# A change to a kernel

A Trainium2 kernel in Tile for eight cores. Each change is traced through the code before it is run; then its result is given, and at the end why.

## The inputs

From the reference program:

~~~python
kernel_name = 'mk_hybrid_d1_jaxref_r8_0824bc'
~~~

The reference program's inputs, by name, type and shape, before any split over the cores:

~~~text
L0_attn_a_x: bfloat16 [1, 1024, 512]
L0_attn_a_wq: bfloat16 [512, 512]
L0_attn_a_wk: bfloat16 [512, 512]
L0_attn_a_wv: bfloat16 [512, 512]
L0_attn_a_wo: bfloat16 [512, 512]
L0_attn_b_Wq: bfloat16 [4096, 512]
L0_attn_b_Wk: bfloat16 [1024, 512]
L0_attn_b_Wv: bfloat16 [1024, 512]
L0_attn_b_Wo: bfloat16 [512, 4096]
L0_attn_b_q_norm_w: bfloat16 [128]
L0_attn_b_k_norm_w: bfloat16 [128]
L0_ffn_W_base: bfloat16 [512, 512]
L0_ffn_b_base: bfloat16 [512]
L0_ffn_W_router: bfloat16 [8, 512]
L0_ffn_lora_A: bfloat16 [8, 16, 512]
L0_ffn_lora_B: bfloat16 [8, 512, 16]
~~~

## The kernel

This version passes the check below.

~~~python
import math
import ml_dtypes
import numpy as np
import concourse.bass as bass
from concourse import mybir
BF = mybir.dt.bfloat16
F32 = mybir.dt.float32
AF = mybir.ActivationFunctionType
AX = mybir.AxisListType
OP = mybir.AluOpType
G8 = [list(range(8))]
ALL = ("core_a", "core_b", "hbm")
NEG = -1e30
def input_shard_spec():
    return {
        "L0_attn_a_wq": (ALL, None),
        "L0_attn_a_wk": (ALL, None),
        "L0_attn_a_wv": (ALL, None),
        "L0_attn_b_Wq": (ALL, None),
        "L0_attn_b_Wk": (ALL, None),
        "L0_attn_b_Wv": (ALL, None),
        "L0_attn_b_Wo": (None, ALL),
    }
def _tables():
    t = np.arange(1024, dtype=np.float64).reshape(8, 128).T
    trig = np.concatenate([np.cos(t), np.sin(t)], axis=1).astype(np.float32)
    u = np.arange(1024)[None, :] - 896 - np.arange(128)[:, None]
    rel = np.where(u <= 0, -u.astype(np.float32), np.float32(-NEG)).astype(np.float32)
    d = np.arange(1024)[None, :] - np.arange(128)[:, None]
    relk = np.where(d >= 0, -d.astype(np.float32), np.float32(NEG)).astype(np.float32)
    start = 2 ** (-(2 ** (-(math.log2(32) - 3))))
    sl = np.array([start * start**i for i in range(32)], dtype=np.float32)
    slopes = np.broadcast_to(sl.reshape(8, 1, 4), (8, 128, 4)).copy()
    i = np.arange(128)
    mask_q = np.where(i[None, :] <= i[:, None], 0.0, NEG).astype(np.float32)
    bsel = np.zeros((128, 240), dtype=np.float32)
    bsel[i, 112 + i % 16] = 1.0
    packed = np.concatenate([np.eye(128, dtype=np.float32), mask_q, mask_q.T, (i[:, None] <= i[None, :]).astype(np.float32), bsel], axis=1).astype(ml_dtypes.bfloat16)
    return trig, rel, relk, slopes, packed
def kernel(tc, ins, outs):
    nc = tc.nc
    out = outs[0]
    trig_np, rel_np, relk_np, slopes_np, packed_np = _tables()
    trig_d = nc.inline_tensor(trig_np, name="trig")
    rel_d = nc.inline_tensor(rel_np, name="rel")
    relk_d = nc.inline_tensor(relk_np, name="relk")
    slopes_d = nc.inline_tensor(slopes_np, name="slopes")
    packed_d = nc.inline_tensor(packed_np, name="packed")
    from contextlib import ExitStack
    with ExitStack() as es:
        es.enter_context(tc.manual_schedule(engines={mybir.EngineType.SP}))
        cst = es.enter_context(tc.sbuf_pool(name="cst", bufs=1))
        wrk = es.enter_context(tc.sbuf_pool(name="wrk", bufs=2))
        phase = {}
        def open_psum(name, nbig, nmid, nmisc):
            if phase:
                phase["es"].close()
            phase["es"] = ExitStack()
            phase["ps"] = phase["es"].enter_context(tc.psum_pool(name=name, bufs=1))
            phase["n"] = (nbig, nmid, nmisc)
            phase["id"] = name
            es.push(lambda *a, e=phase["es"]: e.close() if phase.get("es") is e else None)
        def big():
            return phase["ps"].tile([128, 1024], F32, name="big" + phase["id"], tag="big", bufs=phase["n"][0])
        def mid(shape, dt):
            return phase["ps"].tile(shape, dt, name="mid" + phase["id"], tag="mid", bufs=phase["n"][1])
        def misc(shape, dt):
            return phase["ps"].tile(shape, dt, name="misc" + phase["id"], tag="misc", bufs=phase["n"][2])
        open_psum("pa", 1, 3, 3)
        x_in = ins["L0_attn_a_x"][0]
        xn = cst.tile([128, 8, 512], BF, name="xn")
        packb = cst.tile([128, 752], BF, name="packb")
        wqk = cst.tile([128, 512], BF, name="wqk")
        wv = cst.tile([64, 512], BF, name="wv")
        trig = cst.tile([128, 2, 8], F32, name="trig_s")
        nc.sync.dma_start(out=xn[:, 0, :], in_=x_in[0:128])
        nc.scalar.dma_start(out=packb[:, 0:512], in_=packed_d[:, 0:512])
        nc.sync.dma_start(out=wqk[0:64], in_=ins["L0_attn_a_wq"][:, :])
        nc.scalar.dma_start(out=wqk[64:128], in_=ins["L0_attn_a_wk"][:, :])
        nc.sync.dma_start(out=wv[:], in_=ins["L0_attn_a_wv"][:, :])
        nc.scalar.dma_start(out=trig[:].rearrange("p a b -> p (a b)"), in_=trig_d[:, :])
        nc.sync.dma_start(out=xn[:, 1, :], in_=x_in[128:256])
        nc.sync.dma_start(out=xn[:, 2:4, :], in_=x_in[256:512].rearrange("(j p) c -> p j c", p=128))
        nc.sync.dma_start(out=xn[:, 4:8, :], in_=x_in[512:1024].rearrange("(j p) c -> p j c", p=128))
        xT = cst.tile([128, 4, 1024], BF, name="xT")
        for c in range(4):
            nc.sync.dma_start_transpose(out=xT[:, c, 512:1024], in_=x_in[512:1024, 128 * c:128 * c + 128])
        def weight_T(name, src, rows=512):
            t = cst.tile([128, 4, rows], BF, name=name)
            for c in range(4):
                nc.sync.dma_start_transpose(out=t[:, c, :], in_=src[:, 128 * c:128 * c + 128])
            return t
        relk = cst.tile([128, 1024], F32, name="relk_s")
        nc.sync.dma_start(out=relk[:], in_=relk_d[:, :])
        pid = nc.sync.partition_id()
        slope = cst.tile([128, 4], F32, name="slope")
        nc.sync.dma_start(out=slope[:], in_=slopes_d[bass.ds(pid, 1), :, :].rearrange("o p f -> (o p) f"))
        woT = weight_T("woT", ins["L0_attn_a_wo"])
        wbT = weight_T("wbT", ins["L0_ffn_W_base"])
        wqT = weight_T("wqT", ins["L0_attn_b_Wq"])
        wobT = weight_T("wobT", ins["L0_attn_b_Wo"])
        nc.sync.dma_start(out=packb[:, 512:752], in_=packed_d[:, 512:752])
        la_n = cst.tile([128, 512], BF, name="la_n")
        nc.sync.dma_start(out=la_n[:], in_=ins["L0_ffn_lora_A"][:, :, :].rearrange("e r d -> (e r) d"))
        wr_n = cst.tile([8, 512], BF, name="wr_n")
        nc.sync.dma_start(out=wr_n[:], in_=ins["L0_ffn_W_router"][:, :])
        lb_n = cst.tile([128, 8, 4, 16], BF, name="lb_n")
        nc.sync.dma_start(out=lb_n[:].rearrange("p e a r -> p (e a) r"), in_=ins["L0_ffn_lora_B"][:, :, :].rearrange("e (a p) r -> p (e a) r", p=128))
        wkv_n = cst.tile([128, 2, 512], BF, name="wkv_n")
        nc.sync.dma_start(out=wkv_n[:, 0, :], in_=ins["L0_attn_b_Wk"][:, :])
        nc.sync.dma_start(out=wkv_n[:, 1, :], in_=ins["L0_attn_b_Wv"][:, :])
        bb = cst.tile([1, 512], BF, name="bb")
        nc.sync.dma_start(out=bb[:], in_=ins["L0_ffn_b_base"][:].unsqueeze(0))
        nw = cst.tile([128, 2], BF, name="nw")
        nc.sync.dma_start(out=nw[:, 0:1], in_=ins["L0_attn_b_q_norm_w"][:].unsqueeze(1))
        nc.sync.dma_start(out=nw[:, 1:2], in_=ins["L0_attn_b_k_norm_w"][:].unsqueeze(1))
        rel = cst.tile([128, 1024], F32, name="rel_s")
        nc.sync.dma_start(out=rel[:], in_=rel_d[:, :])
        XR = cst.tile([128, 512], BF, name="XR")
        x_rows = x_in.rearrange("(j r p) f -> r j p f", j=8, r=8)[bass.ds(pid, 1)]
        for j in range(8):
            nc.sync.dma_start(out=XR[16 * j:16 * j + 16], in_=x_rows[0, j])
        ident = packb[:, 0:128]
        mask_q = packb[:, 128:256]
        mask_k = packb[:, 256:384]
        tri = packb[:, 384:512]
        bsel = packb[:, 512:752]
        mhalf = cst.tile([128, 8], F32, name="mhalf")
        nc.vector.memset(mhalf[:], -0.5)
        phalf = cst.tile([128, 4], F32, name="phalf")
        nc.vector.memset(phalf[:], 0.5)
        ones = cst.tile([128, 128], BF, name="ones")
        nc.vector.memset(ones[:], 1.0)
        wsc = cst.tile([128, 1], F32, name="wsc")
        nc.vector.memset(wsc[0:64], 0.25)
        nc.vector.memset(wsc[64:128], 1.0)
        mask_k4 = cst.tile([128, 4, 128], BF, name="mask_k4")
        stage = cst.tile([128, 8, 640], BF, name="stage")
        vaug = cst.tile([128, 8, 4, 17], BF, name="vaug")
        qst = stage[:].rearrange("p j (h x) -> p j h x", x=160)
        kst = stage[:, :, 512:640].rearrange("p j (h x) -> p j h x", x=32)
        nc.vector.memset(stage[:, 0:5, :], 0.0)
        nc.vector.memset(kst[:, 0:5, :, 16], 1.0)
        nc.gpsimd.memset(stage[:, 5:8, :], 0.0)
        nc.gpsimd.memset(kst[:, 5:8, :, 16], 1.0)
        nc.gpsimd.memset(vaug[:], 1.0)
        def evict(dst, src, eng):
            if eng == "a":
                nc.scalar.copy(dst, src)
            else:
                nc.vector.tensor_copy(dst, src)
        def transpose4(dst, src_of, eng, rows=128, n=4):
            pt = misc([128, n, 128], BF)
            for i in range(n):
                nc.tensor.transpose(pt[:, i, 0:rows], src_of(i), ident[0:rows, 0:rows])
            evict(dst, pt[:, :, 0:rows], eng)
        def merge_lists(*lists):
            items = []
            for n, (steps, lo, hi) in enumerate(lists):
                for i, f in enumerate(steps):
                    items.append((lo + (hi - lo) * (i + 0.5) / len(steps), n, i, f))
            items.sort(key=lambda e: e[:3])
            return [e[3] for e in items]
        def run(steps):
            for f in steps:
                f()
        wsum = cst.tile([128, 2], F32, name="wsum")
        wscr = cst.tile([64, 512], BF, name="wscr")
        wng = cst.tile([128, 2], F32, name="wng")
        wqk_c = cst.tile([128, 512], BF, name="wqk_c")
        wv_c = cst.tile([64, 512], BF, name="wv_c")
        wqkvT = cst.tile([128, 4, 192], BF, name="wqkvT")
        FAST = 4
        rst = cst.tile([128, 8], F32, name="rst")
        cs8 = cst.tile([128, 8, 2], F32, name="cs8")
        KT = cst.tile([128, 1024], BF, name="KT")
        Qz = cst.tile([128, 8, 4, 128], BF, name="Qz")
        sums_a = cst.tile([128, 8, 4], F32, name="sums_a")
        Oa = cst.tile([128, 8, 64], BF, name="Oa")
        R1 = cst.tile([128, 8, 64], BF, name="R1")
        ve8 = cst.tile([128, 8], F32, name="ve8")
        def stats(j):
            st = wrk.tile([128, 6], F32, name="bnst", tag="bnst")
            mv = wrk.tile([128, 2], F32, name="bnmv", tag="bnmv")
            nc.vector.bn_stats(st[:], xn[:, j, :])
            nc.vector.bn_aggr(mv[:], st[:])
            nc.vector.tensor_scalar(ve8[:, j:j + 1], mv[:, 1:2], 1e-5, None, OP.add)
        def rstds(j0, j1):
            nc.gpsimd.tensor_tensor(rst[:, j0:j1], ve8[:, j0:j1], mhalf[:, 0:j1 - j0], OP.pow)
            return nc.vector.tensor_mul(cs8[:, j0:j1, :].rearrange("p j i -> p i j"), trig[:, :, j0:j1], rst[:, j0:j1].unsqueeze(1).to_broadcast([128, 2, j1 - j0]))
        def xpose(j, eng):
            transpose4(xT[:, :, 128 * j:128 * j + 128], lambda i: xn[:, j, 128 * i:128 * i + 128], eng)
        proj_act = [None]
        def proj(j):
            pq = misc([128, 192], F32)
            for c in range(4):
                nc.tensor.matmul(pq[:], lhsT=xT[:, c, 128 * j:128 * j + 128], rhs=wqkvT[:, c, :], start=c == 0, stop=c == 3)
            A = wrk.tile([128, 8, 8, 2], F32, name="ropeA", tag="ropeA", bufs=3)
            B = wrk.tile([128, 8, 8, 2], F32, name="ropeB", tag="ropeB", bufs=3)
            nc.scalar.activation(A[:].rearrange("p a b c -> p (a b c)"), pq[:, 0:128], AF.Copy, scale=cs8[:, j, 0:1])
            nc.scalar.activation(B[:].rearrange("p a b c -> p (a b c)"), pq[:, 0:128], AF.Copy, scale=cs8[:, j, 1:2])
            proj_act[0] = nc.scalar.activation(vaug[:, j, :, 0:16], pq[:, 128:192].rearrange("p (h d) -> p h d", h=4), AF.Copy, scale=rst[:, j:j + 1])
            for g, dst in ((4, kst), (0, qst)):
                eng = nc.vector if g and j > 4 else nc.gpsimd
                eng.tensor_tensor(dst[:, j, :, 0:8], A[:, g:g + 4, :, 0], B[:, g:g + 4, :, 1], OP.subtract)
                eng.tensor_tensor(dst[:, j, :, 8:16], A[:, g:g + 4, :, 1], B[:, g:g + 4, :, 0], OP.add)
        def flip_k(j):
            pt = misc([128, 128], BF)
            nc.tensor.transpose(pt[:], stage[:, j, 512:640], ident)
            nc.vector.tensor_copy(KT[:, 128 * j:128 * j + 128], pt[:])
        def flip_q(j):
            pt = misc([128, 4, 128], BF)
            for h in range(4):
                nc.tensor.transpose(pt[:, h, :], stage[:, j, 128 * h:128 * h + 128], ident)
            nc.vector.tensor_copy(Qz[:, j], pt[:])
        n2q = cst.tile([128, 4, 4], F32, name="n2q")
        n2k = cst.tile([128, 8, 4], F32, name="n2k")
        k2 = cst.tile([128, 4], BF, name="k2")
        km = cst.tile([4, 1], F32, name="km")
        dg = cst.tile([4, 4], F32, name="dg")
        onesf = cst.tile([4, 128], F32, name="onesf")
        nc.vector.memset(onesf[:], 1.0)
        c2 = cst.tile([128, 4, 4], F32, name="c2")
        cb = cst.tile([128, 4, 4], F32, name="cb")
        def norms_k(j0, j1):
            n = j1 - j0
            sq = wrk.tile([128, n, 4, 16], BF, name="sqk", tag="sqk")
            nc.vector.tensor_tensor(sq[:], kst[:, j0:j1, :, 0:16], kst[:, j0:j1, :, 0:16], OP.mult)
            nc.vector.reduce_sum(n2k[:, j0:j1, :], sq[:], axis=AX.X)
        def norms_q(j):
            sq = wrk.tile([128, 4, 16], BF, name="sqq", tag="sqq")
            nc.vector.tensor_tensor(sq[:], qst[:, j, :, 0:16], qst[:, j, :, 0:16], OP.mult)
            nc.vector.reduce_sum(n2q[:, j - 4, :], sq[:], axis=AX.X)
            nc.vector.tensor_scalar(n2q[:, j - 4, :], n2q[:, j - 4, :], 1e-12, None, OP.add)
            pool_last[0] = nc.gpsimd.tensor_tensor(c2[:, j - 4, :], n2q[:, j - 4, :], phalf[:], OP.pow)
        def kmax():
            nc.vector.reduce_max(k2[:], n2k[:].rearrange("p j h -> p h j"), axis=AX.X)
            pt = misc([4, 128], BF)
            nc.tensor.transpose(pt[:], k2[:], ident)
            nc.vector.reduce_max(km[:], pt[:], axis=AX.X)
            nc.vector.tensor_scalar(km[:], km[:], 1.0404, 1e-12, OP.mult, OP.add)
            pool_last[0] = nc.gpsimd.tensor_tensor(kmr[:], km[:], phalf[0:4, 0:1], OP.pow)
        sc3 = cst.tile([128, 3, 4, 4], F32, name="sc3")
        smx = cst.tile([128, 4, 4], F32, name="smx")
        def samples_a():
            for n, kk in enumerate((kst[:, 4:8, :, 0:16], kst[:, 0:1, :, 0:16].to_broadcast([128, 4, 4, 16]), kst[:, 1:2, :, 0:16].to_broadcast([128, 4, 4, 16]))):
                sq = wrk.tile([128, 4, 4, 16], BF, name="sqs", tag="sqs", bufs=2)
                nc.vector.tensor_tensor(sq[:], qst[:, 4:8, :, 0:16], kk, OP.mult)
                nc.vector.reduce_sum(sc3[:, n], sq[:], axis=AX.X)
            nc.vector.tensor_tensor(smx[:], sc3[:, 0], sc3[:, 1], OP.max)
            nc.vector.tensor_tensor(smx[:], smx[:], sc3[:, 2], OP.max)
        pool_last = [None]
        kmr = cst.tile([4, 1], F32, name="kmr")
        def bound_a():
            nc.vector.tensor_scalar(dg[:], ident[0:4, 0:4], kmr[:], None, OP.mult)
            kb = misc([128, 4], F32)
            nc.tensor.matmul(kb[:], lhsT=onesf[:], rhs=dg[:], start=True, stop=True)
            nc.vector.tensor_tensor(cb[:], c2[:], kb[:].unsqueeze(1).to_broadcast([128, 4, 4]), OP.mult)
            nc.vector.tensor_scalar(qst[:, 4:8, :, 16], cb[:], -1.0, 74.0, OP.mult, OP.add)
        def max_pass_a(j):
            n = (j + 1) * 128
            steps = []
            def pair(hp):
                S = big()
                for i in range(2):
                    nc.tensor.matmul(S[:, 512 * i:512 * i + n], lhsT=Qz[:, j, hp + i, :], rhs=KT[:, 0:n], start=True, stop=True)
                    nc.tensor.matmul(S[:, 512 * i + n - 128:512 * i + n], lhsT=ident, rhs=mask_q, start=False, stop=True, skip_group_check=True)
                nc.vector.reduce_max(qst[:, j, hp:hp + 2, 16], S[:].rearrange("p (a b) -> p a b", a=2)[:, :, 0:n], axis=AX.X, negate=True)
            def single(h):
                S = big()
                nc.tensor.matmul(S[:, 512:n], lhsT=Qz[:, j, h, :], rhs=KT[:, 512:n], start=True, stop=True)
                nc.tensor.matmul(S[:, n - 128:n], lhsT=ident, rhs=mask_q, start=False, stop=True, skip_group_check=True)
                nc.tensor.matmul(S[:, 0:512], lhsT=Qz[:, j, h, :], rhs=KT[:, 0:512], start=True, stop=True)
                nc.vector.reduce_max(qst[:, j, h, 16:17], S[:, 0:n], axis=AX.X, negate=True)
            if j < 4:
                steps += [lambda: pair(0), lambda: pair(2)]
            else:
                steps += [(lambda h=h: single(h)) for h in range(4)]
            steps.append(lambda: flip_q(j))
            return steps
        last_act = [None]
        last_pe = [None]
        last_dve = [None]
        def exp_pass_a(j, exact):
            box = {}
            def group(kb):
                if "PT" not in box:
                    box["PT"] = wrk.tile([128, 8, 4, 128], BF, name="PTa", tag="PT")
                PT = box["PT"]
                S = mid([128, 4, 128], F32)
                last_pe[0] = nc.tensor.matmul(S[:].rearrange("p a b -> p (a b)"), lhsT=KT[:, 128 * kb:128 * kb + 128], rhs=Qz[:, j].rearrange("p a b -> p (a b)"), start=True, stop=True)
                if kb == j and exact:
                    nc.tensor.matmul(S[:].rearrange("p a b -> p (a b)"), lhsT=ident, rhs=mask_k4[:].rearrange("p a b -> p (a b)"), start=False, stop=True, skip_group_check=True)
                last_act[0] = nc.scalar.activation(PT[:, kb], S[:], AF.Exp)
                if kb == j and not exact:
                    last_dve[0] = nc.vector.scalar_tensor_tensor(PT[:, kb], PT[:, kb], 3e38, tri.unsqueeze(1).to_broadcast([128, 4, 128]), OP.min, OP.mult)
            def pv(hs):
                if hs[0] == 0:
                    box["O"] = misc([128, 4, 17], F32)
                O = box["O"]
                for h in hs:
                    for kb in range(j + 1):
                        nc.tensor.matmul(O[:, h, :], lhsT=box["PT"][:, kb, h, :], rhs=vaug[:, kb, h, :], start=kb == 0, stop=kb == j)
            def norm():
                O = box["O"]
                nc.vector.tensor_scalar(sums_a[:, j, :], O[:, :, 16], 1e-37, None, OP.max)
                rec = wrk.tile([128, 4], F32, name="reca", tag="reca")
                nc.vector.reciprocal(rec[:], sums_a[:, j, :])
                nc.vector.tensor_mul(Oa[:, j, :].rearrange("p (h d) -> p h d", h=4), O[:, :, 0:16], rec[:].unsqueeze(2).to_broadcast([128, 4, 16]))
            order = [j] + list(range(j))
            return [(lambda kb=kb: group(kb)) for kb in order], [lambda: pv([0, 1]), lambda: pv([2, 3]), norm]
        stats(0)
        c0 = rstds(0, 1)
        xpose(0, "a")
        nc.vector.reduce_sum(wsum[:, 0:1], wqk[:], axis=AX.X)
        nc.scalar.activation(wscr[:], wv[:], AF.Copy, accum_out=wsum[0:64, 1:2])
        nc.vector.tensor_scalar(wng[:, 0:1], wsum[:, 0:1], -1.0 / 512, None, OP.mult)
        wc = nc.vector.tensor_scalar(wqk_c[:], wqk[:], wng[:, 0:1], wsc[:], OP.add, OP.mult)
        transpose4(wqkvT[:, :, 0:128], lambda i: wqk_c[:, 128 * i:128 * i + 128], "v")
        nc.vector.tensor_scalar(wng[0:64, 1:2], wsum[0:64, 1:2], -1.0 / 512, None, OP.mult)
        wvc = nc.vector.tensor_scalar(wv_c[:], wv[:], wng[0:64, 1:2], None, OP.add)
        transpose4(wqkvT[:, :, 128:192], lambda i: wv_c[:, 128 * i:128 * i + 128], "v", rows=64)
        with tc.issue_after(wvc.ins):
            stats(1)
            stats(2)
        nc.gpsimd.tensor_copy(mask_k4[:], mask_k.unsqueeze(1).to_broadcast([128, 4, 128]))
        c1 = rstds(1, 3)
        xpose(1, "a")
        proj(0)
        xpose(2, "a")
        proj(1)
        with tc.issue_after(c1.ins):
            stats(3)
            stats(4)
        c2_ = rstds(3, 5)
        with tc.issue_after(c1.ins):
            xpose(3, "v")
        flip_k(0)
        flip_q(0)
        proj(2)
        with tc.issue_after(c2_.ins):
            stats(5)
            stats(6)
            stats(7)
        rstds(5, 8)
        xs = {}
        tl = {}
        for j in range(8):
            xs[j], tl[j] = exp_pass_a(j, j < FAST)
        m = [max_pass_a(j) for j in range(4)]
        proj(3)
        flip_k(1)
        proj(4)
        m[0][0]()
        m[0][1]()
        flip_k(2)
        proj(5)
        flip_q(0)
        flip_q(1)
        proj(6)
        flip_k(3)
        norms_k(0, 4)
        xs[0][0]()
        norms_q(4)
        proj(7)
        flip_k(4)
        flip_k(5)
        norms_q(5)
        flip_k(6)
        flip_k(7)
        norms_k(4, 8)
        kmax()
        with tc.issue_after(pool_last[0].ins):
            norms_q(6)
            norms_q(7)
        decay = cst.tile([128, 8, 4, 128], BF, name="decay")
        def make_decay(h):
            nc.scalar.activation(decay[:, :, h, :], relk[:].rearrange("p (a b) -> p a b", a=8), AF.Exp, scale=slope[:, h:h + 1])
        with tc.issue_after(proj_act[0].ins):
            for h in range(4):
                make_decay(h)
        m[1][0]()
        m[1][1]()
        flip_q(2)
        bound_a()
        samples_a()
        flip_q(1)
        nc.vector.tensor_tensor(smx[:], smx[:], cb[:], OP.subtract)
        smin = cst.tile([128, 1], F32, name="smin")
        nc.vector.tensor_reduce(smin[:], smx[:].rearrange("p a b -> p (a b)"), axis=AX.X, op=OP.min)
        sbad = cst.tile([128, 1], BF, name="sbad")
        nc.vector.tensor_scalar(sbad[:], smin[:], -144.0, None, OP.is_lt)
        bad_ps = misc([1, 1], F32)
        nc.tensor.matmul(bad_ps[:], lhsT=sbad[:], rhs=ones[:, 0:1], start=True, stop=True)
        flag_a = cst.tile([1, 1], mybir.dt.int32, name="flag_a")
        nc.vector.tensor_scalar(flag_a[:], bad_ps[:], 0.5, None, OP.is_gt)
        run(xs[1])
        run(tl[0])
        bad_a = nc.values_load(flag_a[0:1, 0:1], min_val=0, max_val=1)
        with tc.If(bad_a > 0):
            for j in range(FAST, 8):
                nc.vector.memset(qst[:, j, :, 16:17], 0.0)
                flip_q(j)
                run(max_pass_a(j)[:-1])
        flip_q(4)
        flip_q(5)
        run(merge_lists((xs[4], 0.0, 1.0), (tl[1] + [m[2][0], m[2][1]], 0.0, 0.8)))
        flip_q(2)
        flip_q(3)
        run(merge_lists((xs[5], 0.0, 1.0), (tl[4] + [m[3][0], lambda: flip_q(6), m[3][1]], 0.1, 1.0)))
        run(merge_lists((xs[2], 0.0, 1.0), (tl[5], 0.0, 1.0)))
        flip_q(3)
        run(merge_lists((xs[3], 0.0, 1.0), (tl[2] + [lambda: flip_q(7)], 0.1, 0.9)))
        run(merge_lists((xs[6], 0.0, 1.0), (tl[3], 0.1, 0.9)))
        fx = [last_pe[0].ins, last_dve[0].ins]
        arT = cst.tile([128, 4, 136], BF, name="arT")
        lbc = cst.tile([128, 4, 8, 16], BF, name="lbc")
        lbT = cst.tile([128, 512], BF, name="lbT")
        wkvT = cst.tile([128, 4, 256], BF, name="wkvT")
        bbc = cst.tile([128, 512], F32, name="bbc")
        wqk_s = cst.tile([128, 1], F32, name="wqk_s")
        def prep_bbc():
            bbp = misc([128, 512], F32)
            nc.tensor.matmul(bbp[:], lhsT=ones[0:1, :], rhs=bb[:], start=True, stop=True)
            nc.vector.tensor_copy(bbc[:], bbp[:])
        def prep_w():
            nc.vector.tensor_mul(wqk_s[:], nw[:, 0:1], nw[:, 1:2])
            nc.vector.tensor_scalar(wqk_s[:], wqk_s[:], 1.0 / math.sqrt(128.0), None, OP.mult)
        prep = [
            lambda: transpose4(arT[:, :, 0:128], lambda i: la_n[:, 128 * i:128 * i + 128], "v"),
            lambda: transpose4(arT[:, :, 128:136], lambda i: wr_n[:, 128 * i:128 * i + 128], "v", rows=8),
            lambda: nc.vector.tensor_copy(lbc[:], lb_n[:].rearrange("p e a r -> p a e r")),
            lambda: transpose4(lbT[:].rearrange("p (a b) -> p a b", a=4), lambda i: lbc[:, i].rearrange("p e r -> p (e r)"), "v"),
            lambda: transpose4(wkvT[:, :, 0:128], lambda c: wkv_n[:, 0, 128 * c:128 * c + 128], "v"),
            lambda: transpose4(wkvT[:, :, 128:256], lambda c: wkv_n[:, 1, 128 * c:128 * c + 128], "v"),
            prep_bbc,
            prep_w,
        ]
        guard = [woT, wbT, wqT, wobT]
        gscr = cst.tile([128, 4], BF, name="gscr")
        with tc.issue_after(nc.gpsimd.tensor_copy(gscr[:], Oa[:, 4, 0:4]).ins):
            for i, t in enumerate(guard):
                guard_last = nc.gpsimd.tensor_copy(R1[:, 0, 4 * i:4 * i + 4], t[:, :, 0])
        with tc.collective(replica_groups=G8, shared_outs=[R1[:]], sems=1) as cc:
            tot = 0
            def send(j):
                return cc.remote_dma_broadcast_einops(R1[16 * j:16 * j + 16], Oa[:, j, :], remote_sem=cc.sems[0], rearrange="R (S p) f -> S p R f")
            for j in range(6):
                tot += send(j)
            with tc.issue_after(fx[0]), tc.issue_after(fx[1]):
                run(merge_lists((xs[7], 0.0, 1.0), (tl[6], 0.1, 0.7), (prep, 0.3, 0.95)))
            tot += send(6)
            run(tl[7])
            last_act_fence = last_act[0].ins
            tot += send(7)
            cc.wait_inc(cc.sems[0], tot, acquire=[R1[:]])
        open_psum("pb", 0, 5, 3)
        def centre(x, sm, out):
            mn = wrk.tile([128, 1], F32, name="mn", tag="mn")
            nc.vector.tensor_scalar(mn[:], sm[:], -1.0 / 512, None, OP.mult)
            scr = wrk.tile([128, 512], BF, name="scr", tag="scr")
            vs = wrk.tile([128, 1], F32, name="vs", tag="vs")
            nc.scalar.activation(scr[:], x[:], AF.Square, bias=mn[:], accum_out=vs[:])
            if out is not None:
                nc.vector.tensor_scalar(out[:], x[:], mn[:], None, OP.add)
            ve = wrk.tile([128, 1], F32, name="ve", tag="ve")
            nc.vector.tensor_scalar(ve[:], vs[:], 1.0 / 512, 1e-5, OP.mult, OP.add)
            rs = wrk.tile([128, 1], F32, name="rs", tag="rs")
            nc.gpsimd.tensor_tensor(rs[:], ve[:], mhalf[:, 0:1], OP.pow)
            return mn, rs
        def flip4(dst, src):
            for i, eng in ((0, "v"), (2, "a")):
                pt = misc([128, 2, 128], BF)
                for k in range(2):
                    nc.tensor.transpose(pt[:, k, :], src[:, 128 * (i + k):128 * (i + k) + 128], ident)
                evict(dst[:, i:i + 2, :], pt[:], eng)
        def ffn(x, sm, dst, dsum):
            xc = wrk.tile([128, 512], BF, name="xc", tag="xh")
            mn = wrk.tile([128, 1], F32, name="mn", tag="mn")
            nc.vector.tensor_scalar(mn[:], sm[:], -1.0 / 512, None, OP.mult)
            nc.vector.tensor_scalar(xc[:], x[:], mn[:], None, OP.add)
            scr = wrk.tile([128, 512], BF, name="scr", tag="scr")
            vs = wrk.tile([128, 1], F32, name="vs", tag="vs")
            nc.scalar.activation(scr[:], x[:], AF.Square, bias=mn[:], accum_out=vs[:])
            xcT = wrk.tile([128, 4, 128], BF, name="xcT", tag="xcT")
            flip4(xcT[:], xc)
            ve = wrk.tile([128, 1], F32, name="ve", tag="ve")
            nc.vector.tensor_scalar(ve[:], vs[:], 1.0 / 512, 1e-5, OP.mult, OP.add)
            rs = wrk.tile([128, 1], F32, name="rs", tag="rs")
            nc.gpsimd.tensor_tensor(rs[:], ve[:], mhalf[:, 0:1], OP.pow)
            xb = wrk.tile([128, 512], F32, name="xb", tag="xb")
            nc.gpsimd.tensor_tensor(xb[:], x[:], bbc[:], OP.add)
            hr = mid([128, 136], F32)
            for c in range(4):
                nc.tensor.matmul(hr[:], lhsT=xcT[:, c, :], rhs=arT[:, c, :], start=c == 0, stop=c == 3)
            y = mid([128, 512], F32)
            for c in range(4):
                nc.tensor.matmul(y[:], lhsT=xcT[:, c, :], rhs=wbT[:, c, :], start=c == 0, stop=False)
            mx = wrk.tile([128, 8], F32, name="mx", tag="mx")
            nc.vector.max(mx[:], hr[:, 128:136])
            ts = wrk.tile([128, 1], F32, name="ts", tag="ts")
            nc.vector.scalar_tensor_tensor(ts[:], mx[:, 0:1], mx[:, 1:2], rs[:], OP.add, OP.mult)
            nb = wrk.tile([128, 1], F32, name="nb", tag="nb")
            nc.vector.tensor_scalar(nb[:], ts[:], -0.5, None, OP.mult)
            th = wrk.tile([128, 8], F32, name="th", tag="th")
            nc.scalar.activation(th[:], hr[:, 128:136], AF.Tanh, scale=rs[:], bias=nb[:])
            sel = wrk.tile([128, 8], F32, name="sel", tag="sel")
            nc.vector.tensor_scalar(sel[:], hr[:, 128:136], mx[:, 1:2], None, OP.is_ge)
            gate = wrk.tile([128, 8], F32, name="gate", tag="gate")
            nc.vector.scalar_tensor_tensor(gate[:], th[:], 1.0, sel[:], OP.add, OP.mult)
            hg = wrk.tile([128, 8, 16], BF, name="hg", tag="hg")
            nc.vector.tensor_mul(hg[:], hr[:, 0:128].rearrange("p (e r) -> p e r", e=8), gate[:].unsqueeze(2).to_broadcast([128, 8, 16]))
            hT = wrk.tile([128, 1, 128], BF, name="hT", tag="hT")
            transpose4(hT[:], lambda i: hg[:].rearrange("p e r -> p (e r)"), "v", n=1)
            nc.tensor.matmul(y[:], lhsT=hT[:, 0, :], rhs=lbT[:], start=False, stop=True)
            if dsum is None:
                nc.vector.scalar_tensor_tensor(dst, y[:], rs[:], xb[:], OP.mult, OP.add)
            else:
                nc.vector.scalar_tensor_tensor(dst, y[:], rs[:], xb[:], OP.mult, OP.add, accum_out=dsum)
        aT = cst.tile([128, 4, 128], BF, name="aT")
        R1f = R1[:].rearrange("p a b -> p (a b)")
        flip4(aT[:], R1f)
        y = mid([128, 512], F32)
        for c in range(4):
            nc.tensor.matmul(y[:], lhsT=aT[:, c, :], rhs=woT[:, c, :], start=c == 0, stop=c == 3)
        x1 = cst.tile([128, 512], F32, name="x1")
        sm1 = cst.tile([128, 1], F32, name="sm1")
        nc.vector.scalar_tensor_tensor(x1[:], y[:], 1.0, XR[:], OP.mult, OP.add, accum_out=sm1[:])
        x2 = cst.tile([128, 512], F32, name="x2")
        sm2 = cst.tile([128, 1], F32, name="sm2")
        ffn(x1, sm1, x2[:], sm2[:])
        pay2 = cst.tile([128, 4, 128], BF, name="pay2")
        mn, rs = centre(x2, sm2, None)
        xh = wrk.tile([128, 512], BF, name="xh", tag="xh")
        nc.vector.tensor_scalar(xh[:], x2[:], mn[:], rs[:], OP.add, OP.mult)
        flip4(pay2[:], xh)
        XT = cst.tile([128, 8, 512], BF, name="XT")
        with tc.collective(replica_groups=G8, shared_outs=[XT[:]], sems=1) as cc:
            n = cc.remote_dma_broadcast_einops(XT[:], pay2[:].rearrange("p a b -> p (a b)"), remote_sem=cc.sems[0], repeat="R p f -> S p R f")
            cc.wait_inc(cc.sems[0], n, acquire=[XT[:]])
        XTv = XT[:].rearrange("c r (k j p) -> c k j r p", k=4, j=8)
        QB = cst.tile([128, 8, 4, 128], BF, name="QB")
        KB = cst.tile([128, 1024], BF, name="KB")
        VB = cst.tile([128, 8, 129], BF, name="VB")
        Ob = cst.tile([128, 8, 512], BF, name="Ob")
        R3 = cst.tile([128, 8, 512], BF, name="R3")
        km2 = cst.tile([128, 8], F32, name="km2")
        kbd = cst.tile([128, 8], F32, name="kbd")
        shift = cst.tile([128, 8], F32, name="shift")
        gate_b = cst.tile([128, 1], F32, name="gate_b")
        flag = cst.tile([1, 1], mybir.dt.int32, name="flag")
        nc.gpsimd.memset(VB[:, :, 128:129], 1.0)
        with tc.issue_after(guard_last.ins):
            nc.gpsimd.memset(Ob[:], 0.0)
        def project_b(j):
            box = {}
            def mm():
                xj = wrk.tile([128, 4, 128], BF, name="xj", tag="xj", bufs=3)
                nc.vector.tensor_copy(xj[:].rearrange("c k (r p) -> c k r p", r=8), XTv[:, :, j])
                kv = mid([128, 256], F32)
                for c in range(4):
                    nc.tensor.matmul(kv[:], lhsT=xj[:, c, :], rhs=wkvT[:, c, :], start=c == 0, stop=c == 3)
                q = mid([128, 512], F32)
                for c in range(4):
                    nc.tensor.matmul(q[:], lhsT=xj[:, c, :], rhs=wqT[:, c, :], start=c == 0, stop=c == 3)
                box["q"], box["kv"] = q, kv
            def stats():
                q, kv = box["q"], box["kv"]
                ss = wrk.tile([128, 5], F32, name="ss", tag="ss")
                sk1 = wrk.tile([128, 128], BF, name="sk1", tag="sk1")
                nc.scalar.activation(sk1[:], kv[:, 0:128], AF.Square, accum_out=ss[:, 4:5])
                nc.scalar.copy(VB[:, j, 0:128], kv[:, 128:256])
                sq = wrk.tile([128, 4, 128], F32, name="sq", tag="sq")
                box["fa"] = nc.scalar.activation(sq[:].rearrange("p a b -> p (a b)"), q[:], AF.Square).ins
                box["fd"] = nc.vector.reduce_sum(ss[:, 0:4], sq[:], axis=AX.X).ins
                nc.vector.tensor_scalar(ss[:], ss[:], 1.0 / 128.0, 1e-6, OP.mult, OP.add)
                ri = wrk.tile([128, 5], F32, name="ri", tag="ri")
                nc.gpsimd.tensor_tensor(ri[:], ss[:], mhalf[:, 0:5], OP.pow)
                box["ri"] = ri
            def scale():
                qk = wrk.tile([128, 5, 128], BF, name="qkn", tag="qkn")
                nc.scalar.activation(qk[:, 4, :], box["kv"][:, 0:128], AF.Copy, scale=box["ri"][:, 4:5])
                nc.vector.tensor_mul(qk[:, 0:4, :], box["q"][:].rearrange("p (a b) -> p a b", a=4), box["ri"][:, 0:4].unsqueeze(2).to_broadcast([128, 4, 128]))
                box["qk"] = qk
            def flip():
                qk = box["qk"]
                pt = misc([128, 5, 128], BF)
                for i in (4, 0, 1, 2, 3):
                    nc.tensor.transpose(pt[:, i, :], qk[:, i, :], ident)
                nc.vector.tensor_scalar(KB[:, 128 * j:128 * j + 128], pt[:, 4, :], wqk_s[:], None, OP.mult)
                nc.scalar.copy(QB[:, j], pt[:, 0:4, :])
                sk = wrk.tile([128, 128], BF, name="sk", tag="sk")
                nc.gpsimd.tensor_tensor(sk[:], KB[:, 128 * j:128 * j + 128], KB[:, 128 * j:128 * j + 128], OP.mult)
                box["sk"] = sk
            def bound():
                kn = misc([128, 128], F32)
                nc.tensor.matmul(kn[:], lhsT=ones[:], rhs=box["sk"][:], start=True, stop=True)
                nc.vector.reduce_max(km2[:, j:j + 1], kn[:], axis=AX.X)
                if j:
                    nc.vector.tensor_tensor(km2[:, j:j + 1], km2[:, j:j + 1], km2[:, j - 1:j], OP.max)
            return [mm, stats, scale, flip, bound, box]
        def shifts_b(j0, j1):
            cm = wrk.tile([128, j1 - j0], F32, name="cm", tag="cm")
            nc.vector.tensor_scalar(cm[:], km2[:, j0:j1], 1.0201 * 128.0, 1e-12, OP.mult, OP.max)
            nc.gpsimd.tensor_tensor(kbd[:, j0:j1], cm[:], phalf[:, 0:j1 - j0], OP.pow)
            nc.vector.tensor_scalar(shift[:, j0:j1], kbd[:, j0:j1], -1.0, 76.0, OP.mult, OP.add)
        def attend_b(j):
            box = {}
            def group(kb):
                if "PT" not in box:
                    box["PT"] = wrk.tile([128, 8, 4, 128], BF, name="PTb", tag="PT")
                PT = box["PT"]
                S = mid([128, 512], F32)
                nc.tensor.matmul(S[:], lhsT=KB[:, 128 * kb:128 * kb + 128], rhs=QB[:, j].rearrange("p h q -> p (h q)"), start=True, stop=True)
                E = wrk.tile([128, 512], BF, name="Eb", tag="Eb", bufs=4)
                nc.scalar.activation(E[:], S[:], AF.Exp, bias=shift[:, j:j + 1])
                nc.vector.tensor_tensor(PT[:, kb].rearrange("p h q -> p (h q)"), E[:], decay[:, j - kb].rearrange("p h q -> p (h q)"), OP.mult)
            def pv(hs):
                O = mid([128, 2, 129], F32)
                box[hs[0]] = O
                for h in hs:
                    for kb in range(j + 1):
                        nc.tensor.matmul(O[:, h % 2, :], lhsT=box["PT"][:, kb, h, :], rhs=VB[:, kb, :], start=kb == 0, stop=kb == j)
            def norm(hs):
                if hs[0] == 0:
                    box["on"] = wrk.tile([128, 4, 128], BF, name="on", tag="on")
                O = box[hs[0]]
                sm = wrk.tile([128, 2], F32, name="smb", tag="smb")
                nc.vector.tensor_scalar(sm[:], O[:, :, 128], 1e-37, None, OP.max)
                rec = wrk.tile([128, 2], F32, name="recb", tag="recb")
                nc.vector.reciprocal(rec[:], sm[:])
                nc.vector.tensor_mul(box["on"][:, hs[0]:hs[0] + 2, :], O[:, :, 0:128], rec[:].unsqueeze(2).to_broadcast([128, 2, 128]))
            def flip():
                oT = wrk.tile([128, 4, 128], BF, name="oT", tag="oT")
                on = box["on"]
                transpose4(oT[:], lambda i: on[:, i, :], "a")
                box["oT"] = oT
            def outp():
                yb = misc([128, 512], F32)
                for h in range(4):
                    nc.tensor.matmul(yb[:], lhsT=box["oT"][:, h, :], rhs=wobT[:, h, :], start=h == 0, stop=h == 3)
                nc.vector.scalar_tensor_tensor(Ob[:, j, :], yb[:], gate_b[:], Ob[:, j, :], OP.mult, OP.add)
            return [(lambda kb=kb: group(kb)) for kb in range(j + 1)], [lambda: pv([0, 1]), lambda: norm([0, 1]), lambda: pv([2, 3]), lambda: norm([2, 3]), flip, outp]
        def attend_b_exact():
            onx = wrk.tile([128, 8, 4, 128], BF, name="onx", tag="PT")
            with tc.For_i(0, 4, 1) as h:
                for j in range(8):
                    n = (j + 1) * 128
                    tabs = wrk.tile([128, 1024], F32, name="tabx", tag="tabx", bufs=1)
                    nc.vector.tensor_scalar(tabs[:, 0:n], rel[:, 1024 - n:1024], slope[:, bass.ds(h, 1)], -1.0, OP.mult, OP.mult)
                    qx = wrk.tile([128, 128], BF, name="qx", tag="qx")
                    nc.vector.tensor_copy(qx[:], QB[:, j, bass.ds(h, 1), :].rearrange("p o q -> p (o q)"))
                    sb = wrk.tile([128, 1024], F32, name="sbx", tag="sbx", bufs=1)
                    nm = wrk.tile([128, 2], F32, name="nmx", tag="nmx")
                    nc.vector.memset(nm[:], -3e38)
                    for k0 in range(0, n, 512):
                        k1 = min(k0 + 512, n)
                        S = mid([128, 512], F32)
                        nc.tensor.matmul(S[:, 0:k1 - k0], lhsT=qx[:], rhs=KB[:, k0:k1], start=True, stop=True)
                        nc.vector.tensor_tensor_reduce(sb[:, k0:k1], S[:, 0:k1 - k0], tabs[:, k0:k1], 1.0, -3e38, OP.add, OP.max, accum_out=nm[:, k0 // 512:k0 // 512 + 1])
                    mx = wrk.tile([128, 1], F32, name="mxx", tag="mxx")
                    nc.vector.reduce_max(mx[:], nm[:], axis=AX.X)
                    nc.vector.tensor_scalar(mx[:], mx[:], -1.0, None, OP.mult)
                    P = wrk.tile([128, 1024], BF, name="Px", tag="Px", bufs=1)
                    sums = wrk.tile([128, 1], F32, name="sums", tag="sums")
                    nc.scalar.activation(P[:, 0:n], sb[:, 0:n], AF.Exp, bias=mx[:], accum_out=sums[:])
                    pt = misc([128, 8, 128], BF)
                    for kb in range(j + 1):
                        nc.tensor.transpose(pt[:, kb, :], P[:, 128 * kb:128 * kb + 128], ident)
                    PT = wrk.tile([128, 8, 128], BF, name="PTx", tag="PTx", bufs=1)
                    nc.scalar.copy(PT[:, 0:j + 1, :], pt[:, 0:j + 1, :])
                    O = mid([128, 128], F32)
                    for kb in range(j + 1):
                        nc.tensor.matmul(O[:], lhsT=PT[:, kb, :], rhs=VB[:, kb, 0:128], start=kb == 0, stop=kb == j)
                    rec = wrk.tile([128, 1], F32, name="recx", tag="recx")
                    nc.vector.reciprocal(rec[:], sums[:])
                    nc.vector.tensor_scalar(onx[:, j, bass.ds(h, 1), :].rearrange("p o q -> p (o q)"), O[:], rec[:], None, OP.mult)
            with tc.For_i(0, 8, 1) as jj:
                ox = wrk.tile([128, 4, 128], BF, name="ox", tag="on")
                nc.vector.tensor_copy(ox[:], onx[:, bass.ds(jj, 1), :, :].rearrange("p o a b -> p (o a) b"))
                oT = wrk.tile([128, 4, 128], BF, name="oTx", tag="oT")
                transpose4(oT[:], lambda i: ox[:, i, :], "v")
                yb = misc([128, 512], F32)
                for h in range(4):
                    nc.tensor.matmul(yb[:], lhsT=oT[:, h, :], rhs=wobT[:, h, :], start=h == 0, stop=h == 3)
                nc.scalar.copy(Ob[:, bass.ds(jj, 1), :].rearrange("p o c -> p (o c)"), yb[:])
        pb = [project_b(j) for j in range(8)]
        ab = [attend_b(j) for j in range(8)]
        def fenced(f, i):
            if i < 8:
                with tc.issue_after(pb[i][5]["fa"]), tc.issue_after(pb[i][5]["fd"]):
                    f()
            else:
                f()
        for i in range(12):
            steps = []
            for d, k in ((0, (0, 1)), (1, (2,)), (2, (3,)), (3, (4,))):
                if 0 <= i - d < 8:
                    steps += [(lambda f=pb[i - d][n]: fenced(f, i)) if n == 2 else pb[i - d][n] for n in k]
            if i == 7:
                steps.append(lambda: shifts_b(0, 4))
            if i == 10:
                steps.append(lambda: shifts_b(4, 8))
            fill = []
            if i == 8:
                fill = ab[1][0]
            elif i == 9:
                fill = ab[2][0]
            elif i == 10:
                fill = ab[1][1][0:4]
            run(merge_lists((steps, 0.0, 1.0), (fill, 0.1, 1.1)))
        nc.vector.tensor_scalar(gate_b[:], kbd[:, 7:8], 74.0, None, OP.is_le)
        nc.vector.tensor_scalar(flag[:], kbd[0:1, 7:8], 74.0, None, OP.is_gt)
        bad = nc.values_load(flag[0:1, 0:1], min_val=0, max_val=1)
        with tc.If(bad > 0):
            attend_b_exact()
        order = [1, 2, 3, 7, 6, 5, 4, 0]
        y = None
        with tc.collective(replica_groups=G8, shared_outs=[R3[:]], sems=2) as cc:
            def send3(j, k):
                return cc.remote_dma_broadcast_einops(R3[:, j, :], Ob[:, j, :], remote_sem=cc.sems[k], rearrange="R (S p) f -> S (R p) f")
            tot = 0
            prev = ab[1][1][4:]
            pj = 1
            for j in order[1:]:
                cur = ab[j][0] if j != 2 else []
                tails = ab[2][1] if j == 2 else []
                if j == 2:
                    run(prev)
                    tot += send3(1, 0)
                    prev, pj = ab[2][1], 2
                    continue
                run(merge_lists((cur, 0.0, 1.0), (prev, 0.1, 0.9)))
                tot += send3(pj, 0)
                prev, pj = ab[j][1], j
            run(prev)
            n2 = send3(pj, 1)
            cc.wait_inc(cc.sems[0], tot, acquire=[R3[:, 1:8, :]])
            y = mid([128, 512], F32)
            for j in range(1, 8):
                nc.tensor.matmul(y[:], lhsT=bsel[:, 112 - 16 * j:240 - 16 * j], rhs=R3[:, j, :], start=j == 1, stop=False)
            cc.wait_inc(cc.sems[1], n2, acquire=[R3[:, 0, :]])
        nc.tensor.matmul(y[:], lhsT=bsel[:, 112:240], rhs=R3[:, 0, :], start=False, stop=True)
        x3 = cst.tile([128, 512], F32, name="x3")
        sm3 = cst.tile([128, 1], F32, name="sm3")
        nc.vector.scalar_tensor_tensor(x3[:], y[:], 1.0, x2[:], OP.mult, OP.add, accum_out=sm3[:])
        x4 = cst.tile([128, 512], BF, name="x4")
        ffn(x3, sm3, x4[:], None)
        RF = XT
        with tc.collective(replica_groups=G8, shared_outs=[RF[:]], sems=1) as cc:
            n = cc.remote_dma_broadcast_einops(RF[:], x4[:], remote_sem=cc.sems[0], repeat="R p f -> S p R f")
            cc.wait_inc(cc.sems[0], n, acquire=[RF[:]])
        ov = out[0].rearrange("(j r p) f -> j p r f", j=8, r=8)
        for j in range(8):
            nc.sync.dma_start(out=ov[j], in_=RF[16 * j:16 * j + 16])
~~~

## The check

Each version is built for the chip and then run in the instruction-level simulator with its race detector on. The run must end, and the outputs must be finite and agree with the reference within bounds. A version can fail by a data race, a semaphore race, a deadlock, NaN or inf, wrong values, a read of memory that it has not written, or a refusal by the build. The simulator fills memory that was never written with NaN and refuses most reads of bytes that still belong to an earlier tile. Tile gives a tile its slot at its first write; tiles of one tag take their slots in the order in which the code first writes them, while other ready work may be reordered; a deadlock over slots is found when the kernel is built.

## Change 1, to the kernel above

~~~diff
--- before.py
+++ after.py
@@ -285,7 +285,7 @@
             box = {}
             def group(kb):
                 if "PT" not in box:
-                    box["PT"] = wrk.tile([128, 8, 4, 128], BF, name="PTa", tag="PT")
+                    box["PT"] = wrk.tile([128, 8, 4, 128], BF, name="PTa", tag="PT", bufs=3)
                 PT = box["PT"]
                 S = mid([128, 4, 128], F32)
                 last_pe[0] = nc.tensor.matmul(S[:].rearrange("p a b -> p (a b)"), lhsT=KT[:, 128 * kb:128 * kb + 128], rhs=Qz[:, j].rearrange("p a b -> p (a b)"), start=True, stop=True)
@@ -405,13 +405,9 @@
         flip_q(4)
         flip_q(5)
         run(merge_lists((xs[4], 0.0, 1.0), (tl[1] + [m[2][0], m[2][1]], 0.0, 0.8)))
-        flip_q(2)
-        flip_q(3)
-        run(merge_lists((xs[5], 0.0, 1.0), (tl[4] + [m[3][0], lambda: flip_q(6), m[3][1]], 0.1, 1.0)))
-        run(merge_lists((xs[2], 0.0, 1.0), (tl[5], 0.0, 1.0)))
-        flip_q(3)
-        run(merge_lists((xs[3], 0.0, 1.0), (tl[2] + [lambda: flip_q(7)], 0.1, 0.9)))
-        run(merge_lists((xs[6], 0.0, 1.0), (tl[3], 0.1, 0.9)))
+        run(merge_lists((xs[5], 0.0, 1.0), (tl[4] + [lambda: flip_q(2), lambda: flip_q(3), m[3][0], lambda: flip_q(6)], 0.1, 1.0)))
+        run(merge_lists((xs[2], 0.0, 1.0), (tl[5] + [m[3][1]], 0.0, 1.0)))
+        run(merge_lists((xs[6], 0.0, 1.0), (tl[2] + [lambda: flip_q(3), lambda: flip_q(7)], 0.1, 0.9)))
         fx = [last_pe[0].ins, last_dve[0].ins]
         arT = cst.tile([128, 4, 136], BF, name="arT")
         lbc = cst.tile([128, 4, 8, 16], BF, name="lbc")
@@ -445,10 +441,12 @@
             tot = 0
             def send(j):
                 return cc.remote_dma_broadcast_einops(R1[16 * j:16 * j + 16], Oa[:, j, :], remote_sem=cc.sems[0], rearrange="R (S p) f -> S p R f")
-            for j in range(6):
+            for j in (0, 1, 2, 4, 5):
                 tot += send(j)
             with tc.issue_after(fx[0]), tc.issue_after(fx[1]):
-                run(merge_lists((xs[7], 0.0, 1.0), (tl[6], 0.1, 0.7), (prep, 0.3, 0.95)))
+                run(merge_lists((xs[3], 0.0, 1.0), (tl[6], 0.1, 0.7)))
+                run(merge_lists((xs[7], 0.0, 1.0), (tl[3], 0.1, 0.4), (prep, 0.3, 0.95)))
+            tot += send(3)
             tot += send(6)
             run(tl[7])
             last_act_fence = last_act[0].ins
@@ -539,11 +537,11 @@
             n = cc.remote_dma_broadcast_einops(XT[:], pay2[:].rearrange("p a b -> p (a b)"), remote_sem=cc.sems[0], repeat="R p f -> S p R f")
             cc.wait_inc(cc.sems[0], n, acquire=[XT[:]])
         XTv = XT[:].rearrange("c r (k j p) -> c k j r p", k=4, j=8)
-        QB = cst.tile([128, 8, 4, 128], BF, name="QB")
-        KB = cst.tile([128, 1024], BF, name="KB")
+        QB = Qz
+        KB = KT
         VB = cst.tile([128, 8, 129], BF, name="VB")
-        Ob = cst.tile([128, 8, 512], BF, name="Ob")
-        R3 = cst.tile([128, 8, 512], BF, name="R3")
+        Ob = xT[:].rearrange("p c t -> p (c t)").rearrange("p (j f) -> p j f", j=8)
+        R3 = xn
         km2 = cst.tile([128, 8], F32, name="km2")
         kbd = cst.tile([128, 8], F32, name="kbd")
         shift = cst.tile([128, 8], F32, name="shift")
@@ -551,7 +549,7 @@
         flag = cst.tile([1, 1], mybir.dt.int32, name="flag")
         nc.gpsimd.memset(VB[:, :, 128:129], 1.0)
         with tc.issue_after(guard_last.ins):
-            nc.gpsimd.memset(Ob[:], 0.0)
+            nc.gpsimd.memset(Ob, 0.0)
         def project_b(j):
             box = {}
             def mm():
@@ -608,7 +606,7 @@
             box = {}
             def group(kb):
                 if "PT" not in box:
-                    box["PT"] = wrk.tile([128, 8, 4, 128], BF, name="PTb", tag="PT")
+                    box["PT"] = wrk.tile([128, 8, 4, 128], BF, name="PTb", tag="PT", bufs=3)
                 PT = box["PT"]
                 S = mid([128, 512], F32)
                 nc.tensor.matmul(S[:], lhsT=KB[:, 128 * kb:128 * kb + 128], rhs=QB[:, j].rearrange("p h q -> p (h q)"), start=True, stop=True)
@@ -642,7 +640,7 @@
                 nc.vector.scalar_tensor_tensor(Ob[:, j, :], yb[:], gate_b[:], Ob[:, j, :], OP.mult, OP.add)
             return [(lambda kb=kb: group(kb)) for kb in range(j + 1)], [lambda: pv([0, 1]), lambda: norm([0, 1]), lambda: pv([2, 3]), lambda: norm([2, 3]), flip, outp]
         def attend_b_exact():
-            onx = wrk.tile([128, 8, 4, 128], BF, name="onx", tag="PT")
+            onx = wrk.tile([128, 8, 4, 128], BF, name="onx", tag="PT", bufs=3)
             with tc.For_i(0, 4, 1) as h:
                 for j in range(8):
                     n = (j + 1) * 128
@@ -699,38 +697,34 @@
                     steps += [(lambda f=pb[i - d][n]: fenced(f, i)) if n == 2 else pb[i - d][n] for n in k]
             if i == 7:
                 steps.append(lambda: shifts_b(0, 4))
-            if i == 10:
-                steps.append(lambda: shifts_b(4, 8))
             fill = []
             if i == 8:
-                fill = ab[1][0]
+                fill = ab[2][0]
             elif i == 9:
-                fill = ab[2][0]
+                fill = ab[3][0]
             elif i == 10:
-                fill = ab[1][1][0:4]
+                fill = ab[2][1][0:4]
             run(merge_lists((steps, 0.0, 1.0), (fill, 0.1, 1.1)))
-        nc.vector.tensor_scalar(gate_b[:], kbd[:, 7:8], 74.0, None, OP.is_le)
-        nc.vector.tensor_scalar(flag[:], kbd[0:1, 7:8], 74.0, None, OP.is_gt)
+        nc.vector.tensor_scalar(flag[:], km2[0:1, 7:8], 74.0 * 74.0 / (1.0201 * 128.0), None, OP.is_gt)
+        nc.vector.tensor_scalar(gate_b[:], km2[:, 7:8], 74.0 * 74.0 / (1.0201 * 128.0), None, OP.is_le)
+        shifts_b(4, 8)
         bad = nc.values_load(flag[0:1, 0:1], min_val=0, max_val=1)
         with tc.If(bad > 0):
             attend_b_exact()
-        order = [1, 2, 3, 7, 6, 5, 4, 0]
+        order = [2, 3, 7, 6, 5, 4, 1, 0]
         y = None
         with tc.collective(replica_groups=G8, shared_outs=[R3[:]], sems=2) as cc:
             def send3(j, k):
                 return cc.remote_dma_broadcast_einops(R3[:, j, :], Ob[:, j, :], remote_sem=cc.sems[k], rearrange="R (S p) f -> S (R p) f")
             tot = 0
-            prev = ab[1][1][4:]
-            pj = 1
-            for j in order[1:]:
-                cur = ab[j][0] if j != 2 else []
-                tails = ab[2][1] if j == 2 else []
-                if j == 2:
-                    run(prev)
-                    tot += send3(1, 0)
-                    prev, pj = ab[2][1], 2
-                    continue
-                run(merge_lists((cur, 0.0, 1.0), (prev, 0.1, 0.9)))
+            prev = ab[2][1][4:]
+            pj = 2
+            run(merge_lists((ab[7][0], 0.0, 1.0), (prev + ab[3][1], 0.0, 0.9)))
+            tot += send3(2, 0)
+            tot += send3(3, 0)
+            prev, pj = ab[7][1], 7
+            for j in order[3:]:
+                run(merge_lists((ab[j][0], 0.0, 1.0), (prev, 0.1, 0.9)))
                 tot += send3(pj, 0)
                 prev, pj = ab[j][1], j
             run(prev)
~~~

### Trace

**Step 1, the hunks.**
- Phase A `PT`: now `bufs=3`, 8192 B per slot.
- Phase A schedule: the order becomes 4, 5, 2, 6, and `flip_q(2)`, `flip_q(3)`, `m[3][0]`, `m[3][1]` move. This touches `Qz`, `stage`, and the tags big, mid and misc.
- First collective: `send(3)` is postponed, and `xs[3]` and `tl[3]` move inside it.
- Buffers: `QB = Qz`, `KB = KT`, `Ob` is a view of `xT`, `R3 = xn`.
- `memset(Ob, 0.0)` takes the view itself.
- `PTb` and `onx`: `bufs=3`.
- Phase B: fills are now blocks 2 and 3, `flag` and `gate_b` come from `km2`, and `shifts_b(4, 8)` follows them.
- Last collective: order 2, 3, 7, 6, 5, 4, 1, 0.

**Step 2, tag PT.** All three users of `tag="PT"` say `bufs=3`, so the tag has one size. Phase A first writes come in the order 0, 1, 4, 5, 2, 6, 3, 7.
- 0, 1 and 4 take slots 0, 1 and 2.
- 5 needs slot 0, whose readers are in `tl[0]`, run before the `If`.
- 2 needs slot 1; `tl[1]` ran beside `xs[4]`.
- 6 needs slot 2; `tl[4]` ran beside `xs[5]`.
- 3 needs the slot of 5, and `tl[5]` ran beside `xs[2]`.
- 7 needs the slot of 2, and `tl[2]` ran beside `xs[6]`.

Every reader that frees a slot is written before its next owner, so there is no cycle. The space change is +8 KiB for the slot against 8+2+8+8 KiB of removed tiles, a net reduction.

**Step 3, does each `Qz[:, j]` hold the right row 16?** For j=2, the raw `flip_q(2)` follows `m[1]`, and `m[2][0]`, `m[2][1]` run beside `xs[4]`. The new `flip_q(2)`, fourth in the list beside `xs[5]`, carries the maxima, and `xs[2]` comes in the next call.

For j=3, the list runs `flip_q(3)` and then `m[3][0]`. At that flip, `qst[:, 3, :, 16]` is still the memset zero. `m[3][0]` writes maxima of heads 0 and 1 to `stage` only. `m[3][1]`, in the next call, reads `Qz[:, 3, 2:4]`, still raw. The final `flip_q(3)` stands beside `xs[6]`, after both pairs, and `xs[3]` follows. No stale maximum is used.

For j=6, `flip_q(6)` is in the `xs[5]` call and `xs[6]` two calls later. `flip_q(7)` is in the `xs[6]` call, ahead of `xs[7]`. `bound_a` wrote row 16 for 4 to 7 earlier, or the `If` replaced it.

**Step 4, PSUM in phase A.** The tags remain 1 big of two banks, 3 mid and 3 misc: 8 banks. Could an open `O` starve the flips? One `O` is open at a time. In the `xs[3]` call only `tl[6]` uses misc. In the `xs[7]` call `tl[3]` and `prep` overlap, needing one `O` and one short-lived tile. Three slots suffice. `big` is used by `m[3][0]` and `m[3][1]` in turn, each freed by its `reduce_max`.

**Step 5, the first collective.** The early sends 0, 1, 2, 4, 5 read rows of `Oa` normalised by `tl[0]`, `tl[1]`, `tl[2]`, `tl[4]`, `tl[5]`, all written above. `send(3)` follows `tl[3]`, `send(6)` follows `tl[6]`, `send(7)` follows `tl[7]`. Eight sends add to `tot`, as `wait_inc` needs. `fx` holds the last matmul and the last masking op of `xs[6]`, both earlier than everything under the `issue_after`, so these edges point backwards and cannot close a loop.

**Step 6, `QB = Qz`, `KB = KT`.** Shapes agree: [128, 8, 4, 128] and [128, 1024], BF. The first new write of `QB[:, j]` is `nc.scalar.copy(QB[:, j], pt[:, 0:4, :])`. The last old readers are the `xs[7]` matmuls on another engine. Both accesses name the same tile, so the dependency tracker sees WAR; besides, the data reach `project_b` only through `tl[7]`, `send(7)` and the XT exchange. The dynamic read `QB[:, j, bass.ds(h, 1), :]` keeps its shape.

**Step 7, `Ob` over `xT`.** 4·1024 = 8·512 elements per partition, contiguous, so both rearranges are legal, and `Ob[:, j, :]` is 512 contiguous elements. The memset on GpSimd writes SBUF bf16. Can it pass the `proj` matmuls or the transposing DMAs? The view keeps the tile's tensor, as `qst` does over `stage`, so WAR against `proj(0..7)` is recorded; those matmuls waited for the DMAs of columns 512:1024. No later line reads `xT` as `xT`.

**Step 8, `R3 = xn`, written by peers.** Might a fast core write into `xn` while a slower one still runs `bn_stats` or `xpose`? A core reaches `send3` only after `cc.wait_inc(cc.sems[0], n, acquire=[XT[:]])`, needing every peer's `pay2`. A peer's `pay2` comes from `R1`, which needs every core's attention, and so that peer's statistics and transposes of all of `xn`. `shared_outs=[R3[:]]` declares the buffer too; how the ready signal is built is not printed. The loading DMAs were consumed by `stats(0..7)`. The data chain alone closes this.

**Step 9, phase B fills.** `shifts_b(0, 4)` at i=7 reads `km2[:, 0:4]`; `bound` of block 3 ran at i=6. At i=8 `ab[2][0]` reads `KB` blocks 0..2, `QB[:, 2]` and `shift[:, 2]`, flipped by i=4. At i=9 `ab[3][0]` needs block 3, flipped at i=5. At i=8 `scale` of block 7 (place 0.17) precedes the first group (0.27), and its `q` and `kv` hold two of five mid slots, leaving three. At i=10 `pv` and `norm` of block 2 close their `O`.

**Step 10, flag.** The old test was sqrt(130.57·km2) > 74; the new one is km2 > 5476/130.57, about 41.94: the same test up to rounding. `bound(7)` at i=10 writes `km2[:, 7:8]` as the running maximum, equal in every partition through the ones matmul. `shifts_b(4, 8)` comes before any block from 4 up.

**Step 11, the `If` and the end.** Before `onx`, PT slots are held by ab2 (already read) and ab3 (live), leaving room. One `on` slot is live for block 2, leaving one for `ox`. Afterwards `ab[7]` runs beside the rest of 2 and all of 3, then `send3(2, 0)` and `send3(3, 0)`. The loop over 6, 5, 4, 1, 0 sends 7, 6, 5, 4, 1. That makes seven sends on `sems[0]`, then block 0 on `sems[1]`. Block 1 now gets its groups and whole tail here, once. PT holds 3 and 7 together, then pairs: enough.

**Step 12, weighing.** No fault was found. The riskiest new access is the peers' write into `xn`, closed by the XT `wait_inc` that depends on every core's `pay2`. Next is the memset over `xT`, resting on tracking through the view. The forecast is that the version passes.

Verdict before the run: it passes the check (chance of passing: 88 in 100).

### Result

The version passed the check.

## Why change 1 passed

A near version read memory that it had not written, or went out of bounds:

~~~text
concourse.bass_interp.WorkerFailure: Worker process crashed during simulation: 1 (exit code 1), 2 (exit code 1), 3 (exit code 1), 4 (exit code 1), 5 (exit code 1), 6 (exit code 1), 7 (exit code 1), 8 (exit code 1)
Worker 1 raised RuntimeError: Attempt to read data for sbuf tensor Qz_202 (id: 42) accessed memory that's uninitialized
(The other workers' errors are in this exception's `raised`, and on stderr.)
~~~

From that version to this one:

~~~diff
--- before.py
+++ after.py
@@ -406,5 +406,5 @@
         flip_q(5)
         run(merge_lists((xs[4], 0.0, 1.0), (tl[1] + [m[2][0], m[2][1]], 0.0, 0.8)))
-        run(merge_lists((xs[5], 0.0, 1.0), (tl[4] + [lambda: flip_q(2), m[3][0], lambda: flip_q(3), lambda: flip_q(6)], 0.1, 1.0)))
+        run(merge_lists((xs[5], 0.0, 1.0), (tl[4] + [lambda: flip_q(2), lambda: flip_q(3), m[3][0], lambda: flip_q(6)], 0.1, 1.0)))
         run(merge_lists((xs[2], 0.0, 1.0), (tl[5] + [m[3][1]], 0.0, 1.0)))
         run(merge_lists((xs[6], 0.0, 1.0), (tl[2] + [lambda: flip_q(3), lambda: flip_q(7)], 0.1, 0.9)))
~~~

The fragile place is block 3's query tile. `m[3][0]` is `pair(0)`, which multiplies `Qz[:, 3, 0]` and `Qz[:, 3, 1]` by `KT[:, 0:512]`. The change removed the standalone `flip_q(2)` and `flip_q(3)` before the `xs[5]` call, and that `flip_q(3)` was the first write of `Qz[:, 3]`. What keeps the version right is `lambda: flip_q(3)` standing before `m[3][0]` in the merged list. Within one list, `merge_lists` keeps the items' order, so the flip is written first and the matmul depends on it.

The near version differs only here: it lists `m[3][0]` before `lambda: flip_q(3)`. The pair then read part of `Qz` that no earlier line had written. The message names `Qz_202` and "uninitialized". It gives no instruction, but the one line that differs only moves `flip_q(3)` from after `m[3][0]` to before it, so the block is 3 and the heads are those that `pair(0)` reads, 0 and 1. The rule, that the part of a tile that a matmul reads must be written before it is read, comes from the check and the message. Tile's dependencies follow the written program and cannot turn a later write into the source of an earlier read.

The second `flip_q(3)`, beside `xs[6]`, has another task: it brings in the maxima after `m[3][0]` and `m[3][1]`, before `xs[3]`.

On a chip. No chip run of this version is shown, and a pass in the simulator leaves that open.

The trace in hindsight. The forecast was right. Step 3 decided it: it puts `flip_q(3)` before `m[3][0]`, though it asks only about stale maxima and never says that this flip is the first write of `Qz[:, 3]`. Step 12 ranks `xn` as riskiest instead.

Step 7, "those matmuls waited for the DMAs of columns 512:1024": only `proj(4)` to `proj(7)` read those columns.

Step 8, "transposes of all of xn": `xpose` runs for rows 0 to 3 only; `stats` reads all eight. Also "reaches `send3` only after `cc.wait_inc`": that call holds no engine; the reads of `XT` through `XTv` wait, and the data chain from them gives the order.

The pass settles in the simulator the doubts about tracking through the `xT` view and about peers writing `xn`.

To carry over. When standalone producers such as `flip_q` calls are moved into a merged schedule, find the first write of each block and check that it stands before the first reader, separately from the later rewrite that refreshes it.
